# A change to a kernel

A Trainium2 kernel in raw Bass. Each change is traced through the code before it is run; then its result is given, and at the end why.

## The inputs

From the reference program:

~~~python
kernel_name = 'mk_gnn_preln_d1_gnn_r64_1d95f7'
_drawn_inputs = setup_inputs
def setup_inputs(seed: int=0):
    np.random.seed(seed)
    _w = jnp.asarray
    def _rec_inputs():
        import jax
        import jax.numpy as jnp
        _gk = jax.random.key(seed)
        x = -0.0009044 + 1 * jax.random.normal(jax.random.fold_in(_gk, 1), (100000, 32), jnp.float32)
        src = jax.random.randint(jax.random.fold_in(_gk, 2), (25000,), 0, 100000, jnp.int32)
        dst = jnp.minimum((100000 * jax.random.uniform(jax.random.fold_in(_gk, 3), (25000,)) ** 2.0).astype(jnp.int32), 99999)
        _o = jnp.argsort(dst, stable=True)
        src = src[_o]
        dst = dst[_o]
        edge_attr3_2x32 = -8.16379e-05 + 0.999858 * jax.random.normal(jax.random.fold_in(_gk, 12), (25000, 2, 32), jnp.float32)
        return (x, src, dst, edge_attr3_2x32)
    x, src, dst, edge_attr3_2x32 = _rec_inputs()
    def _L0_gnn_setup():
        import jax, jax.numpy as jnp
        import numpy as np
        N = 50000
        E = 25000
        H = 2
        F = 32
        IN = 32
        OUT = 32
        NEG_SLOPE = 0.2
        key = jax.random.key(seed)
        ks = jax.random.split(key, 11)
        s = 0.1
        return {'feat': jax.random.normal(ks[0], (N, IN), jnp.float32), 'r_feat': jax.random.normal(ks[1], (E, H, F), jnp.float32), 'src': jax.random.randint(ks[2], (E,), 0, N), 'dst': jax.random.randint(ks[3], (E,), 0, N), 'W1': jax.random.normal(ks[4], (IN, OUT), jnp.float32) * s, 'b1': jnp.zeros((OUT,), jnp.float32), 'W2s': jax.random.normal(ks[5], (IN, H * F), jnp.float32) * s, 'b2s': jnp.zeros((H * F,), jnp.float32), 'W2d': jax.random.normal(ks[6], (IN, H * F), jnp.float32) * s, 'b2d': jnp.zeros((H * F,), jnp.float32), 'attn': jax.random.normal(ks[7], (1, H, F), jnp.float32) * s}
    _L0_gnn_all = _L0_gnn_setup()
    _L0_gnn_in = {k: v for k, v in _L0_gnn_all.items() if k in ('W1', 'b1', 'W2s', 'b2s', 'W2d', 'b2d', 'attn')}
    del _L0_gnn_all
    return {'x': x, 'src': src, 'dst': dst, 'edge_attr3_2x32': edge_attr3_2x32, 'L0_gnn_W1': _L0_gnn_in['W1'], 'L0_gnn_b1': _L0_gnn_in['b1'], 'L0_gnn_W2s': _L0_gnn_in['W2s'], 'L0_gnn_b2s': _L0_gnn_in['b2s'], 'L0_gnn_W2d': _L0_gnn_in['W2d'], 'L0_gnn_b2d': _L0_gnn_in['b2d'], 'L0_gnn_attn': _L0_gnn_in['attn']}
def setup_inputs(seed=0):
    import zlib
    import numpy as np
    out = dict(_drawn_inputs(seed))
    spreads = {'L0_gnn_b1': (0.0, 0.1), 'L0_gnn_b2s': (0.0, 0.8), 'L0_gnn_b2d': (0.0, 0.8)}
    factors = {'edge_attr3_2x32': 8.0, 'L0_gnn_W2s': 8.0, 'L0_gnn_W2d': 8.0, 'L0_gnn_attn': 8.0}
    for name, (base, spread) in spreads.items():
        noise = np.random.default_rng([zlib.crc32(name.encode()), seed]).standard_normal(out[name].shape)
        drawn = base * np.exp(spread * noise) if base else spread * noise
        out[name] = jnp.asarray(drawn.astype(out[name].dtype))
    for name, factor in factors.items():
        out[name] = (out[name] * factor).astype(out[name].dtype)
    return out
~~~

## The kernel

This version passes the check below. Parts that the changes do not touch are left out, as marked.

~~~python
import concourse.bass as bass
from concourse import mybir
from contextlib import ExitStack
def gnn_kernel(nc, x, src, dst, edge_attr, W1, b1, W2s, b2s, W2d, b2d, attn, out):
    fp32, bf16, i32 = mybir.dt.float32, mybir.dt.bfloat16, mybir.dt.int32
    ALU, ACT, AX = mybir.AluOpType, mybir.ActivationFunctionType, mybir.AxisListType
    ds = bass.ds
    N, F = x.shape
    E, H, _ = edge_attr.shape
    HF = H * F
    P = 128
    G = P // F
    EPS, SLOPE = 1e-5, 0.2
    BIG = 1.5e38
    NOWHERE = 2 * N
    EP = 128
    C = -(-E // EP)
    CA = 64
    COLS = (CA, C - CA)
    COL0 = (0, CA)
    EDGE0 = (0, EP * CA)
    EXT0 = (0, CA + 2)
    CB = COLS[1]
    LASTROW = E - EDGE0[1] - (EP - 1) * CB
    PADS = CB - LASTROW
    EA = 112
    EARLY = 4
    SINGLE = 7
    SINGLE0 = C - SINGLE
    AT_ONCE = 4
    STORED = 4
    STORED_AT_ONCE = 6
    assert C % G == 0 and CA % G == 0 and 0 < LASTROW <= CB and EARLY <= G
    def block_cols(k):
        return slice(COL0[k], COL0[k] + COLS[k])
    def groups_of(c, sizes, total):
        out_ = []
        for n in sizes:
            out_.append((c, n))
            c += n
        assert sum(sizes) == total and all(n % G == 0 for n in sizes)
        return tuple(out_)
    def units_of(n):
        return tuple((c, min(2 * G, n - c)) for c in range(0, n, 2 * G))
    NC = 16
    GA = CA // NC
    GROUPS = groups_of(0, [NC] * GA, CA) + groups_of(CA, [NC] * (CB // NC - 1) + [12, CB % NC + 4], CB)
    NG = len(GROUPS)
    UNITS = [units_of(n) for _, n in GROUPS]
    FIRST = [sum(len(u) for u in UNITS[:g]) for g in range(NG + 1)]
# ... lines 51 to 58 left out
    def third_with(g):
        t = g - GA
        return t if 0 <= t < T3[0] else None
    def rows_before(g):
        return FIRST3[min(max(g - GA, 0), T3[0])]
    PIECE = 2500
    PIECES = E // PIECE
    KEY = 1 << 15
    assert PIECES * PIECE == E and EP * C < KEY
    PN = 125
    PA = 112
    NN = N // PN
    U = 4 * G
    MU = 4
    MN = MU * U
    NU = NN // U
    CHUNKS = tuple((u, min(MU, NU - u)) for u in range(0, NU, MU))
    M = len(CHUNKS)
    XB = 3
    assert N == PN * NN and NN == NU * U
    MBEFORE = 2
    assert M - MBEFORE <= NG - 2
    x_n = x.rearrange("(p n) f -> p n f", p=PN)
    out_n = out.rearrange("(p n) f -> p n f", p=PN)
    BIAS_STEPS = 9
    WEIGHT_DMAS = 16 * 7
    r_e = edge_attr.rearrange("e h f -> e (h f)")
    ctx = ExitStack()
    with ctx:
        def sb(name, shape, dt=fp32):
            return ctx.enter_context(nc.sbuf_tensor(name, shape, dt))
        def pb(name):
            return ctx.enter_context(nc.psum_tensor(name, [P, 512], fp32))
        def sem(name):
            return ctx.enter_context(nc.semaphore(name))
        def flat(v):
            return v.rearrange("p a b -> p (a b)")
        def over(v, w=F):
            return v.rearrange("p (a b) -> p a b", b=1).to_broadcast([*v.shape, w])
        ident = sb("ident", [P, P])
        w2s_blocks = sb("w2s_blocks", [P, G * HF])
        w2d_blocks = sb("w2d_blocks", [P, G * HF])
        w1_blocks = sb("w1_blocks", [P, G * F])
        w_all = [sb(f"w_all{i}", [P, w.shape[1]]) for i, w in enumerate((W2s, W2d, W1))]
        ones = sb("ones", [P, P], bf16)
        BIAS = {"b2s": (0, G * HF), "b2sd": (G * HF, 2 * G * HF), "b1": (2 * G * HF, 2 * G * HF + G * F)}
        NB = 2 * G * HF + G * F
        PARTS = (0, 32, 64)
        bias_parts = sb("bias_parts", [P, NB], bf16)
        attn_all = sb("attn_all", [P, HF])
        eps = sb("eps", [P, 1])
        ones_col = sb("ones_col", [P, 1])
        src_idx = sb("src_idx", [EP, C], i32)
        dst_idx = sb("dst_idx", [EP, C], i32)
        dst_ext = sb("dst_ext", [EP, C + 4], i32)
        dst_f = sb("dst_f", [EP, C + 4])
        cont = sb("cont", [EP, C])
        cnext = sb("cnext", [EP, C])
        last = sb("last", [EP, C])
        head = sb("head", [EP, C])
        tail_f = sb("tail_f", [EP, C])
        reset = sb("reset", [EP, C])
        reset_next = sb("reset_next", [EP, C])
        reset_head = sb("reset_head", [EP, C])
        reset_tail = sb("reset_tail", [EP, C])
        close = sb("close", [EP, C])
        cont_in = sb("cont_in", [EP, C])
        scat_idx = sb("scat_idx", [EP, C], i32)
        single_idx = sb("single_idx", [1, EP * SINGLE], i32)
        fix_f = sb("fix_f", [EP, 2])
        fix_idx = sb("fix_idx", [EP, 2], i32)
        whole = sb("whole", [EP, 4, F])
        whole_row = sb("whole_row", [F, 4, EP])
        reset_row = sb("reset_row", [F, 4, EP])
        border = sb("border", [EP, 1], i32)
        border_f = sb("border_f", [EP, 1])
        mask = sb("mask", [EP, CA])
        state = sb("state", [H, 6])
        downs = sb("downs", [EP, 1])
        unsorted = sb("unsorted", [1, 1], i32)
        er = sb("er", [EP, C, HF])
        ends = sb("ends", [EP, 2, C, F])
        base = ends[:, 1, :, :]
# ... lines 142 to 147 left out
        hte = [sb(f"hte{i}", [P, 4 * EP]) for i in (0, 1)]
# ... lines 149 to 170 left out
        fix_in = sb("fix_in", [EP, F])
        fix_t = sb("fix_t", [F, EP])
        fix_rows = [sb(f"fix_rows{k}", [EP, F]) for k in (0, 1)]
        col_place = sb("col_place", [EP, 1], i32)
        col_src = sb("col_src", [EP, 1], i32)
        col_dst = sb("col_dst", [EP, 1], i32)
        col_attr = sb("col_attr", [EP, HF])
        cont_f = [sb(f"cont_f{b}", [EP, F, max(N3)]) for b in (0, 1)]
        ut = sb("ut", [P, 2 * EP])
        xce_flat = xce[:].rearrange("p s c f -> p (s c f)")
        sqe_flat = sqe[:].rearrange("p s c f -> p (s c f)")
        bias = xce_flat[:, 0:NB]
        b2d_row = xce_flat[:, NB:NB + G * HF]
        bias_rest = sqe_flat[:, 0:NB]
        bias_part = flat(leak[:])[:, 0:3 * NB // 2].bitcast(bf16).rearrange("p (a b) -> p a b", a=3)
        ends_flat = ends[:].rearrange("p s c f -> p (s c f)")
        others = ends_flat[:, 0:PIECE].bitcast(i32)
        others_key = ends_flat[:, PIECE:2 * PIECE]
        others_no = ends_flat[:, 2 * PIECE:3 * PIECE]
# ... lines 190 to 195 left out
        def last_part(k):
            at, n = [COL0[k] * F], N3[k]
            def reuse(a, b):
                v = ends_flat[:, at[0]:at[0] + a * b].rearrange("p (a b) -> p a b", b=b)
                at[0] += a * b
                assert at[0] <= (COL0[k] + COLS[k]) * F
                return v
            return reuse(n * H, F), [reuse(F, n), reuse(F, n)], reuse(F, n), [reuse(n, F), reuse(n, F)]
        z, run_of, closed_of, run_t = zip(*(last_part(k) for k in (0, 1)))
        def f_by_c(v, n):
            return flat(v)[:, 0:F * n].rearrange("p (f c) -> p f c", c=n)
        def block_of(t):
            return (0, t) if t < T3[0] else (1, t - T3[0])
# ... lines 209 to 217 left out
        def in_psum(n, parts=EP):
            at = few[0]
            few[0] += n
            assert few[0] <= 512
            return ps_few[0:parts, at:at + n]
# ... lines 223 to 232 left out
        src_sorted = nc.dram_tensor("src_sorted", [EP * C, 1], i32, kind="Internal").ap()
        dst_sorted = nc.dram_tensor("dst_sorted", [EP * C, 1], i32, kind="Internal").ap()
        src_single = nc.dram_tensor("src_single", [EP * SINGLE, 1], i32, kind="Internal").ap()
        scat_single = nc.dram_tensor("scat_single", [EP * STORED, 1], i32, kind="Internal").ap()
        attr_sorted = nc.dram_tensor("attr_sorted", [EP * C, HF], fp32, kind="Internal").ap()
        s_src = [sem(f"s_src{k}") for k in (0, 1)]
# ... lines 239 to 242 left out
        s_w = sem("s_w")
        s_attr = [sem(f"s_attr{k}") for k in (0, 1)]
        s_ident = sem("s_ident")
        s_const = sem("s_const")
        s_blocks = sem("s_blocks")
        s_load = [sem(f"s_load{b}") for b in range(XB)]
        s_store = [sem(f"s_store{b}") for b in range(XB)]
        s_early = sem("s_early")
        s_sorted = sem("s_sorted")
        s_single = sem("s_single")
        s_single_idx = sem("s_single_idx")
        s_again = sem("s_again")
        s_flag0 = sem("s_flag0")
        s_downs = sem("s_downs")
        s_down = sem("s_down")
        s_flag = sem("s_flag")
        s_iota = sem("s_iota")
        s_others = sem("s_others")
        s_prep = sem("s_prep")
        s_differ = sem("s_differ")
        s_count = sem("s_count")
# ... lines 264 to 330 left out
        s_scat = sem("s_scat")
        s_single_scat = sem("s_single_scat")
# ... lines 333 to 348 left out
        def biased(which):
            c0, c1 = BIAS[which]
            return bias_parts[:, c0:c1]
        def rows_full(k):
            return ((0, EP, CA),) if k == 0 else ((0, EA, CB), (EA, EP - 1, CB), (EP - 1, EP, LASTROW))
        def gathered(g):
            c0, n = GROUPS[g]
            early = EARLY if g == 0 else 0
            single = SINGLE if g == NG - 1 else 0
            return 16 * (2 * (n - early) - single)
        IDX_DMAS = (1, 3 + (PADS > 0))
        def load_indices(engine, k, tile, of, done):
            c0 = COL0[k]
            for p0, p1, n in rows_full(k):
                e0 = EDGE0[k] + p0 * COLS[k]
                engine.dma_start(tile[p0:p1, c0:c0 + n],
                                 of[e0:e0 + (p1 - p0 - 1) * COLS[k] + n].rearrange("(p c) -> p c", c=n)).then_inc(done[k], 16)
            if k == 1 and PADS:
                engine.dma_start(tile[EP - 1:EP, C - PADS:C], of[0:PADS].rearrange("(p c) -> p c", p=1)).then_inc(done[k], 16)
        EXT_DMAS = 6
        def here_of(v, k):
            return v[:, EXT0[k] + 1:EXT0[k] + 1 + COLS[k]]
        def prev_of(v, k):
            return v[:, EXT0[k]:EXT0[k] + COLS[k]]
        def next_of(v, k):
            return v[:, EXT0[k] + 2:EXT0[k] + 2 + COLS[k]]
        def move(engine, m, out_of_x):
            u, n = CHUNKS[m]
            for p0, p1 in ((0, PA), (PA, PN)):
                here = xm[m % XB][p0:p1, 0:n * U, :]
                there = slice(u * U, (u + n) * U)
                if out_of_x:
                    engine.dma_start(here, x_n[p0:p1, there, :]).then_inc(s_load[m % XB], 16)
                else:
                    engine.dma_start(out_n[p0:p1, there, :], here).then_inc(s_store[m % XB], 16)
        block = ctx.enter_context(nc.Block(no_gpsimd_drain=True))
        @block.sync
        def _(sp):
            load_indices(sp, 0, dst_idx, dst, s_dst)
            sp.wait_ge(s_pads, 1)
            one_row = lambda a, b: dst[a:b].rearrange("(p c) -> p c", p=1)
            sp.dma_start(dst_ext[0:1, 1:CA + 2], one_row(0, CA + 1)).then_inc(s_ext, 16)
            for k, p0, p1 in ((0, 1, EA + 1), (0, EA + 1, EP), (1, 0, EA), (1, EA, EP - 1)):
                n = COLS[k]
                sp.dma_start(dst_ext[p0:p1, EXT0[k]:EXT0[k] + n + 2],
                             bass.AP(tensor=dst.tensor, offset=dst.offset + EDGE0[k] + p0 * n - 1, ap=[[n, p1 - p0], [1, n + 2]])
                             ).then_inc(s_ext, 16)
            sp.dma_start(dst_ext[EP - 1:EP, EXT0[1]:EXT0[1] + LASTROW + 1], one_row(E - LASTROW - 1, E)).then_inc(s_ext, 16)
            sp.dma_start(border[:], dst[EDGE0[1] - 1:EDGE0[1]].rearrange("(a c) -> a c", a=1).to_broadcast([EP, 1])
                         ).then_inc(s_border, 16)
            def load_attr(k):
                for p0, p1, n in rows_full(k):
                    e0 = EDGE0[k] + p0 * COLS[k]
                    sp.dma_start(er[p0:p1, COL0[k]:COL0[k] + n, :],
                                 r_e[e0:e0 + (p1 - p0 - 1) * COLS[k] + n, :].rearrange("(p c) j -> p c j", c=n)
                                 ).then_inc(s_attr[k], 16)
                if k == 1 and PADS:
                    sp.dma_start(er[EP - 1:EP, C - PADS:C, :], r_e[0:PADS, :].rearrange("(p c) j -> p c j", p=1)
                                 ).then_inc(s_attr[1], 16)
            sp.wait_ge(s_w, WEIGHT_DMAS)
            move(sp, 0, True)
            load_indices(sp, 1, dst_idx, dst, s_dst)
            load_attr(0)
            for m in range(1, XB):
                move(sp, m, True)
            load_attr(1)
            sp.wait_ge(s_single_idx, 32)
            for q in range(EP // AT_ONCE):
                n = AT_ONCE * SINGLE
                _, nodes = nc.values_load_multi_w_load_instructions(
                    single_idx[0:1, q * n:(q + 1) * n], engines=[mybir.EngineType.SP], min_val=0, max_val=N - 1,
                    skip_runtime_bounds_check_because="src has nodes of x")
                for i, v in enumerate(nodes):
                    p, j = q * AT_ONCE + i // SINGLE, SINGLE0 + i % SINGLE
                    sp.dma_start(ends[p:p + 1, 0, j, :], x[ds(v, 1), :]).then_inc(s_single, 16)
            sp.wait_ge(s_row, 1)
            sp.dma_start(scat_single.rearrange("(p c) w -> p (c w)", c=STORED), scat_idx[:, 0:STORED]).then_inc(s_single_idx, 16)
            sp.wait_ge(s_single_idx, 48)
            sp.dma_start(single_idx[0:1, 0:EP * STORED], scat_single.rearrange("(a p) w -> a (p w)", a=1)).then_inc(s_single_idx, 16)
            sp.wait_ge(s_single_idx, 64)
            for b in range(XB):
                sp.wait_ge(s_store[b], 32 * len(range(b, M, XB)))
            for p0 in range(0, EP, STORED_AT_ONCE):
                e0, e1 = p0 * STORED, min(p0 + STORED_AT_ONCE, EP) * STORED
                _, nodes = nc.values_load_multi_w_load_instructions(
                    single_idx[0:1, e0:e1], engines=[mybir.EngineType.SP], min_val=0, max_val=N - 1,
                    skip_runtime_bounds_check_because="a DMA to NOWHERE is skipped")
                for i, v in enumerate(nodes):
                    p, j = p0 + i // STORED, i % STORED
                    sp.dma_start(out[ds(v, 1), :], base[p:p + 1, j, :], bounds_check="skip_entire_dma").then_inc(s_single_scat, 16)
            sp.wait_ge(s_single_scat, 16 * EP * STORED)
        @block.gpsimd
        def _(pool):
            nc.gpsimd.memset(ident[:], 0.0).then_inc(s_ident, 1)
            pool.wait_ge(s_ident, 1)
            nc.gpsimd.affine_select(out=ident[:], in_=ident[:], compare_op=ALU.not_equal, fill=1.0, base=0,
                                    pattern=[[-1, P]], channel_multiplier=1).then_inc(s_ident, 1)
            def gather(j, done):
                for side, idx in ((0, src_idx), (1, dst_idx)):
                    if side == 0 and j >= SINGLE0:
                        continue
                    nc.gpsimd.indirect_dma_start(
                        ends[:, side, j, :], None, x,
                        bass.IndirectOffsetOnAxis(ap=idx[:, j:j + 1], axis=0)).then_inc(done, 16)
            pool.wait_ge(s_src[0], 16 * IDX_DMAS[0])
            pool.wait_ge(s_dst[0], 16 * IDX_DMAS[0])
            for j in range(EARLY):
                gather(j, s_early)
            pool.wait_ge(s_flag, 1)
            flag = pool.value_load(unsorted[0:1, 0:1], min_val=0, max_val=1)
            with pool.If(flag != 0):
                pool.wait_ge(s_early, 32 * EARLY)
                pool.wait_ge(s_src[1], 16 * IDX_DMAS[1])
                pool.wait_ge(s_dst[1], 16 * IDX_DMAS[1])
                for k in (0, 1):
                    nc.gpsimd.iota(iota_i[:, block_cols(k)], pattern=[[1, COLS[k]]], base=EDGE0[k], channel_multiplier=COLS[k]
                                   ).then_inc(s_iota, 1)
                nc.gpsimd.iota(iota_o, pattern=[[1, PIECE]], base=0, channel_multiplier=0).then_inc(s_iota, 1)
                with pool.Fori(0, PIECES) as j:
                    nc.gpsimd.dma_start(others, dst[ds(j * PIECE, PIECE)].rearrange("(a c) -> a c", a=1).to_broadcast([EP, PIECE])
                                        ).then_inc(s_others, 16)
                    pool.wait_ge(s_piece, j + 1)
                    pool.sem_inc(s_go, 1)
                with pool.Fori(0, C) as c:
                    pool.wait_ge(s_col, 4 * c + 4)
                    pool.sem_inc(s_go, 1)
                    for sorted_, col in ((src_sorted, col_src[:]), (dst_sorted, col_dst[:]), (attr_sorted, col_attr[:])):
                        nc.gpsimd.indirect_dma_start(sorted_, bass.IndirectOffsetOnAxis(ap=col_place[:], axis=0), col, None,
                                                     bounds_check=EP * C - 1, oob_is_err=False).then_inc(s_colscat, 16)
                pool.wait_ge(s_colscat, 3 * 16 * C)
                for k in (0, 1):
                    rows_of = lambda v: v[EDGE0[k]:EDGE0[k] + EP * COLS[k], :].rearrange("(p c) w -> p (c w)", p=EP)
                    nc.gpsimd.dma_start(src_idx[:, block_cols(k)], rows_of(src_sorted)).then_inc(s_reload, 16)
                    nc.gpsimd.dma_start(flat(er[:, block_cols(k), :]), rows_of(attr_sorted)).then_inc(s_reload, 16)
                one = lambda a, b: dst_sorted[a:b, :].rearrange("(p c) w -> p (c w)", p=1)
                nc.gpsimd.dma_start(dst_ext[0:1, 1:CA + 2], one(0, CA + 1)).then_inc(s_reload, 16)
                for k, p0 in ((0, 1), (1, 0)):
                    n = COLS[k]
                    nc.gpsimd.dma_start(dst_ext[p0:p0 + EP - 1, EXT0[k]:EXT0[k] + n + 2],
                                        bass.AP(tensor=dst_sorted.tensor, offset=dst_sorted.offset + EDGE0[k] + p0 * n - 1,
                                                ap=[[n, EP - 1], [1, n + 2]])).then_inc(s_reload, 16)
                nc.gpsimd.dma_start(dst_ext[EP - 1:EP, EXT0[1]:EXT0[1] + CB + 1], one(EP * C - CB - 1, EP * C)).then_inc(s_reload, 16)
                nc.gpsimd.dma_start(border[:], bass.AP(tensor=dst_sorted.tensor, offset=dst_sorted.offset + EDGE0[1] - 1,
                                                       ap=[[0, EP], [1, 1]])).then_inc(s_reload, 16)
                pool.wait_ge(s_resort, 2)
                for j in range(EARLY):
                    gather(j, s_again)
                pool.wait_ge(s_again, 32 * EARLY)
            for g, (c0, n) in enumerate(GROUPS):
                if g == GA:
                    pool.wait_ge(s_src[1], 16 * IDX_DMAS[1])
                    pool.wait_ge(s_dst[1], 16 * IDX_DMAS[1])
                for j in range(c0, c0 + n):
                    if j >= EARLY:
                        gather(j, s_gather[g])
            for b in range(XB):
                pool.wait_ge(s_store[b], 32 * len(range(b, M, XB)))
            def store_rows(idx, of):
                nc.gpsimd.indirect_dma_start(out, bass.IndirectOffsetOnAxis(ap=idx, axis=0), of, None,
                                             bounds_check=N - 1, oob_is_err=False).then_inc(s_scat, 16)
            for t, (c0, n) in enumerate(GROUPS3):
                k, _ = block_of(t)
                if t in (T0[1], NG3 - 1):
                    f = 0 if t == T0[1] else 1
                    pool.wait_ge(s_fixs, f + 1)
                    store_rows(fix_idx[:, f:f + 1], fix_rows[f][:])
                for i, (c, m) in enumerate(UNITS3[t]):
                    pool.wait_ge(s_row, FIRST3[t] + i + 1)
                    for j in range(max(c0 + c, STORED), c0 + c + m):
                        store_rows(scat_idx[:, j:j + 1], base[:, j, :])
            pool.wait_ge(s_scat, 16 * (C - STORED + 2))
        @block.scalar
        def _(act):
            load_indices(act, 0, src_idx, src, s_src)
            for dest, w in zip(w_all, (W2s, W2d, W1)):
                act.dma_start(dest[:], bass.AP(tensor=w.tensor, offset=w.offset, ap=[[0, G], [w.shape[1], F], [1, w.shape[1]]])
                              ).then_inc(s_w, 16)
            for dest, v in ((bias[:, 0:G * HF], b2s), (b2d_row, b2d), (bias[:, 2 * G * HF:NB], b1)):
                m = v.shape[0]
                act.dma_start(dest, bass.AP(tensor=v.tensor, offset=v.offset, ap=[[0, EP], [0, G], [1, m]])).then_inc(s_w, 16)
            act.dma_start(attn_all[:], attn.rearrange("a h f -> a (h f)").to_broadcast([P, HF])).then_inc(s_w, 16)
            load_indices(act, 1, src_idx, src, s_src)
            act.wait_ge(s_sorted, 1)
            act.wait_ge(s_src[1], 16 * IDX_DMAS[1])
            act.dma_start(src_single.rearrange("(p c) w -> p (c w)", c=SINGLE), src_idx[:, SINGLE0:C]).then_inc(s_single_idx, 16)
            act.wait_ge(s_single_idx, 16)
            act.dma_start(single_idx[0:1, 0:EP * SINGLE], src_single.rearrange("(a p) w -> a (p w)", a=1)).then_inc(s_single_idx, 16)
            act.wait_ge(s_const, 1)
            act.wait_ge(s_w, WEIGHT_DMAS)
            for dest, w in zip((w2s_blocks, w2d_blocks, w1_blocks), w_all):
                m = w.shape[1]
                for c in range(G):
                    nc.scalar.activation(dest[c * F:(c + 1) * F, c * m:(c + 1) * m], w[c * F:(c + 1) * F, :], ACT.Copy
                                         ).then_inc(s_blocks, 1)
            def node_square(m):
                n = CHUNKS[m][1] * U
                act.wait_ge(s_mcent, m + 1)
                nc.scalar.activation(sqm[:, 0:n, :], xcm[:, 0:n, :], ACT.Square).then_inc(s_msq, 1)
            def node_sqrt(m):
                n = CHUNKS[m][1] * U
                act.wait_ge(s_mvar, m + 1)
                nc.scalar.activation(stdm[:, 0:n], varm[:, 0:n], ACT.Sqrt, scale=1.0 / F, bias=eps[0:PN, :]).then_inc(s_mstd, 1)
            def node_relu(m):
                u0, n = CHUNKS[m]
                for u in range(u0, u0 + n):
                    act.wait_ge(s_tm, u + 1)
                    if u > 1:
                        act.wait_ge(s_om, u - 1)
                    nc.scalar.activation(htm[u % 2][:], ps_tm[:, 0:4 * PN], ACT.Relu).then_inc(s_htm, 1)
            def edge_relu(g, i):
                c, n = UNITS[g][i]
                q = FIRST[g] + i
                act.wait_ge(s_te, q + 1)
                if q > 1:
                    act.wait_ge(s_b, q - 1)
                nc.scalar.activation(hte[q % 2][:, 0:n // G * 2 * EP], ps_te[:, 0:n // G * 2 * EP], ACT.Relu).then_inc(s_hte, 1)
            def edge_small(g, i):
                c, n = UNITS[g][i]
                q = FIRST[g] + i
                act.wait_ge(s_s, q + 1)
                if q:
                    act.wait_ge(s_leak, q)
                nc.scalar.activation(small_s[:, 0:n * HF], ps_s[0:EP, 0:n * HF], ACT.Copy, scale=SLOPE).then_inc(s_small, 1)
            def node_store(m):
                act.wait_ge(s_done, CHUNKS[m][0] + CHUNKS[m][1])
                move(act, m, False)
            def node_load(m):
                act.wait_ge(s_store[m % XB], 32 * (m // XB))
                move(act, m, True)
# ... lines 578 to 585 left out
            def softmax_exp(k):
                for h in range(H):
                    act.wait_ge(s_less, H * k + h + 1)
                    p = prob[:, h, block_cols(k)]
                    nc.scalar.activation(p, p, ACT.Exp).then_inc(s_exp, 1)
            def third_exp(t):
                k, _ = block_of(t)
                c0, n = GROUPS3[t]
                if t > 1:
                    act.wait_ge(s_run, t - 1)
                nc.scalar.activation(
                    f_by_c(cont_f[t % 2][:], n),
                    cont_in[:, c0:c0 + n].rearrange("p (a c) -> p a c", a=1).to_broadcast([EP, F, n]),
                    ACT.Copy).then_inc(s_contf, 1)
                act.wait_ge(s_z, t + 1)
                nc.scalar.activation(z[k], z[k], ACT.Exp).then_inc(s_ez, 1)
            def third_rows(t):
                k, u = block_of(t)
                act.wait_ge(s_run, t + 1)
                if t > 1:
                    act.wait_ge(s_tu, FIRST3[t - 1])
                nc.scalar.activation(run_t[k][u % 2], run_of[k][u % 2].rearrange("p f c -> p c f"), ACT.Copy).then_inc(s_runt, 1)
                for i, (c, m) in enumerate(UNITS3[t]):
                    q = FIRST3[t] + i
                    act.wait_ge(s_tu, q + 1)
                    if q:
                        act.wait_ge(s_ou, q)
                    nc.scalar.activation(ut[:, 0:m // G * EP], ps_te[:, 0:m // G * EP], ACT.Copy).then_inc(s_ut, 1)
            for g, (c0, n) in enumerate(GROUPS):
                m = MBEFORE + g
                t = third_with(g)
                act.wait_ge(s_ecent, g + 1)
                nc.scalar.activation(sqe[:, :, 0:n, :], xce[:, :, 0:n, :], ACT.Square).then_inc(s_esq, 1)
                act.wait_ge(s_evar, g + 1)
                nc.scalar.activation(stde[:, 0:2 * n], vare[:, 0:2 * n], ACT.Sqrt, scale=1.0 / F, bias=eps[0:EP, :]).then_inc(s_estd, 1)
                if m - 1 < M:
                    node_store(m - 1)
                if m < M:
                    node_square(m)
                if t is not None:
                    third_exp(t)
                edge_relu(g, 0)
                if m < M:
                    node_sqrt(m)
                for i in range(1, len(UNITS[g])):
                    edge_relu(g, i)
                for i in range(len(UNITS[g])):
# ... lines 633 to 651 left out
        def _(pe):
            pe.wait_ge(s_downs, 1)
            nc.tensor.matmul(ps_te[0:1, 0:1], downs[:], ones_col[0:EP, :], start=True, stop=True).then_inc(s_down, 1)
            pe.wait_ge(s_ident, 2)
            def node_units(m):
                u0, n = CHUNKS[m]
                pe.wait_ge(s_mnorm, m + 1)
                def transposes(u):
                    if u > 0:
                        pe.wait_ge(s_htm, u)
                    for g in range(4):
                        a = (u - u0) * U + g * G
                        t = nc.tensor.transpose(ps_tm[:, g * PN:(g + 1) * PN], flat(xcm[:, a:a + G, :]), ident[0:PN, 0:PN])
                    t.then_inc(s_tm, 1)
# ... lines 666 to 686 left out
            def edge_transposes(g, i):
                c, n = UNITS[g][i]
                q = FIRST[g] + i
                if q:
                    pe.wait_ge(s_hte, q)
                for a in range(n // G):
                    for side in (0, 1):
                        o = 2 * a + side
                        t = nc.tensor.transpose(ps_te[:, o * EP:(o + 1) * EP],
                                                flat(xce[:, side, c + a * G:c + (a + 1) * G, :]), ident[0:EP, 0:EP])
                t.then_inc(s_te, 1)
            def softmax_rows(k):
                c0, c1 = COL0[k], COL0[k] + COLS[k] - 1
                for r, (left, right) in enumerate(((left_max, right_max), (left_sum, right_sum))):
                    e, w = 12 * k + 6 * r, 6 * k + 3 * r + 1
                    pe.wait_ge(s_ends, e + 2)
                    nc.tensor.transpose(ps_tm[0:H, 0:EP], fwd[:, :, c1], ident[0:EP, 0:EP]).then_inc(s_rowt, 1)
                    pe.wait_ge(s_ends, e + 4)
                    nc.tensor.transpose(ps_en[0:H, 0:EP], bwd[:, :, c0], ident[0:EP, 0:EP]).then_inc(s_rowt, 1)
                    pe.wait_ge(s_ends, e + 5)
                    nc.tensor.transpose(ps_s[0:EP, 0:H], left[0:H, 0:EP], ident[0:H, 0:H])
                    pe.wait_ge(s_ends, e + 6)
                    nc.tensor.transpose(ps_s[0:EP, H:2 * H], right[0:H, 1:EP + 1], ident[0:H, 0:H]).then_inc(s_rowt, 1)
            def third(t):
                k, u = block_of(t)
# ... lines 712 to 727 left out
            def fix(k):
                last_run = run_of[k][(T3[k] - 1) % 2][:, :, N3[k] - 1]
                nc.tensor.transpose(ps_tm[0:F, 0:EP], last_run, ident[0:EP, 0:EP]).then_inc(s_fixt, 1)
                pe.wait_ge(s_fix, 3 * k + 1)
                nc.tensor.transpose(ps_tm[0:EP, P:P + F], left_sum[:, 0:EP], ident[0:F, 0:F]).then_inc(s_fixt, 1)
                pe.wait_ge(s_fix, 3 * k + 2)
                nc.tensor.transpose(ps_tm[0:F, 2 * P:2 * P + EP], fix_in[:], ident[0:EP, 0:EP]).then_inc(s_fixt, 1)
                pe.wait_ge(s_fix, 3 * k + 3)
                nc.tensor.matmul(ps_tm[0:EP, 3 * P:3 * P + F], fix_t[:], w1_blocks[0:F, 0:F], start=True, stop=True).then_inc(s_fixt, 1)
            for g, (c0, n_all) in enumerate(GROUPS):
                if g == NG - 1:
# ... lines 739 to 741 left out
                for i, (c, n) in enumerate(UNITS[g]):
# ... lines 743 to 751 left out
                    def products(ps, m, which, factors):
                        for a in range(n // G):
                            o = ps[0:EP, a * G * m:(a + 1) * G * m]
                            nc.tensor.matmul(o, ones[:, 0:EP], biased(which), start=True, stop=False)
                            for f, (rows_t, w) in enumerate(factors):
                                mm = nc.tensor.matmul(o, rows_t[a], w[:], start=False, stop=f == len(factors) - 1)
                        return mm
                    products(ps_s, HF, "b2sd", ((hs, w2s_blocks), (hd, w2d_blocks))).then_inc(s_s, 1)
                    if q:
                        pe.wait_ge(s_er, q)
                    products(ps_en, HF, "b2s", ((hs, w2s_blocks),)).then_inc(s_en, 1)
                    if q:
                        pe.wait_ge(s_base, q)
# ... lines 765 to 778 left out
            pe.wait_ge(s_state, 5)
            nc.tensor.transpose(ps_s[0:EP, 0:H], right_max[0:H, 0:EP], ident[0:H, 0:H]).then_inc(s_kappa, 1)
            pe.wait_ge(s_bw, 1)
            for c in range(CA):
# ... lines 783 to 788 left out
        def _(dve):
            V = nc.vector
            V.memset(dst_ext[0:1, 0:1], NOWHERE)
            V.memset(dst_ext[96:EP, EXT0[1] + LASTROW:C + 4], NOWHERE).then_inc(s_pads, 1)
            V.memset(ones_col[:], 1.0)
            V.memset(eps[:], EPS)
# ... lines 795 to 809 left out
            dve.wait_ge(s_down, 1)
            V.tensor_scalar(unsorted[:], ps_te[0:1, 0:1], 1.0, None, ALU.min).then_inc(s_flag, 1)
            dve.wait_ge(s_flag, 1)
            flag = dve.value_load(unsorted[0:1, 0:1], min_val=0, max_val=1)
            with dve.If(flag != 0):
                for k in (0, 1):
                    dve.wait_ge(s_attr[k], 16 * IDX_DMAS[k])
                dve.wait_ge(s_border, 16)
                dve.wait_ge(s_iota, 3)
# ... lines 819 to 830 left out
                with V.Fori(0, PIECES) as j:
                    dve.wait_ge(s_others, 16 * j + 16)
                    V.tensor_scalar(others_key, others, float(KEY), None, ALU.mult).then_inc(s_prep, 1)
                    with V.Fori(0, C) as c:
                        dve.wait_ge(s_prep, len(prep) + 1 + 2 * j)
# ... lines 836 to 838 left out
                        V.tensor_scalar(differ, differ, own_no[:, ds(c, 1)], None, ALU.is_lt, ALU.add,
                                        accum_out=smaller[:, ds(c, 1)]).then_inc(s_count, 1)
                        dve.wait_ge(s_count, j * C + c + 1)
                    V.tensor_tensor(place, place, smaller, ALU.add).then_inc(s_prep, 1)
                    dve.wait_ge(s_prep, len(prep) + 2 + 2 * j)
                    V.tensor_scalar(own_no, own_no, -float(PIECE), None, ALU.add).then_inc(s_piece, 1)
                    dve.wait_ge(s_piece, j + 1)
                V.tensor_copy(place_i, place).then_inc(s_place, 1)
                dve.wait_ge(s_place, 1)
                with V.Fori(0, C) as c:
                    for to, of in ((col_place, place_i), (col_src, src_idx), (col_dst, own_dst)):
                        V.tensor_copy(to[:], of[:, ds(c, 1)]).then_inc(s_col, 1)
                    V.tensor_copy(col_attr[:], er[:, ds(c, 1), :].rearrange("p a j -> p (a j)")).then_inc(s_col, 1)
                    dve.wait_ge(s_colscat, 48 * c + 48)
                dve.wait_ge(s_reload, 16 * 9)
                for k in (0, 1):
                    V.tensor_scalar(dst_idx[:, block_cols(k)], here_of(dst_ext, k), float(N - 1), None, ALU.min
                                    ).then_inc(s_resort, 1)
                dve.wait_ge(s_again, 32 * EARLY)
            count = [0]
            def step(ins):
                count[0] += 1
                ins.then_inc(s_setup, 1)
                dve.wait_ge(s_setup, count[0])
            dve.wait_ge(s_border, 16)
            V.tensor_copy(border_f[:], border[:]).then_inc(s_sorted, 1)
            dve.wait_ge(s_sorted, 1)
            step(V.tensor_copy(dst_f[:], dst_ext[:]))
            here, prev, following = ([of(dst_f, k) for k in (0, 1)] for of in (here_of, prev_of, next_of))
            real, keep, moved = reset[:], reset_head[:], reset_tail[:]
            both = [block_cols(k) for k in (0, 1)]
            step(V.tensor_scalar(mask[:], here[0], border_f[:], None, ALU.is_equal))
            for k, b in enumerate(both):
                step(V.tensor_scalar(real[:, b], here[k], float(N), None, ALU.is_lt))
# ... lines 873 to 877 left out
            for k, b in enumerate(both):
                step(V.tensor_tensor_scan(head[:, b], cont[:, b], cont[:, b], 1.0, ALU.mult, ALU.mult))
                step(V.tensor_tensor_scan(tail_f[:, b][:, ::-1], cnext[:, b][:, ::-1], cnext[:, b][:, ::-1], 1.0, ALU.mult, ALU.mult))
                c0, c1 = b.start, b.stop - 1
                V.tensor_copy(whole[:, 2 * k, :], head[:, c1:c1 + 1].to_broadcast([EP, F])).then_inc(s_whole, 1)
                V.tensor_copy(whole[:, 2 * k + 1, :], tail_f[:, c0:c0 + 1].to_broadcast([EP, F])).then_inc(s_whole, 1)
            step(V.tensor_copy(cont_in[:], cont[:]))
            for k, b in enumerate(both):
                step(V.memset(cont_in[:, b].rearrange("p (a c) -> p a c", c=N3[k])[:, :, 0], 0.0))
            step(V.tensor_tensor(close[:], last[:], head[:], ALU.mult))
            step(V.tensor_tensor(keep, last[:], close[:], ALU.subtract))
            for k, b in enumerate(both):
                step(V.scalar_tensor_tensor(moved[:, b], here[k], float(NOWHERE), keep[:, b], ALU.subtract, ALU.mult))
            step(V.tensor_scalar(scat_idx[:], moved, float(NOWHERE), None, ALU.add))
            for k, b in enumerate(both):
                step(V.scalar_tensor_tensor(moved[:, b], here[k], float(NOWHERE), close[:, b], ALU.subtract, ALU.mult))
                step(V.reduce_sum(fix_f[:, k:k + 1], moved[:, b], AX.X))
            step(V.tensor_scalar(fix_idx[:], fix_f[:], float(NOWHERE), None, ALU.add))
            step(V.tensor_scalar(reset[:], cont[:], -1.0, BIG, ALU.add, ALU.mult))
            step(V.tensor_scalar(reset_next[:], cnext[:], -1.0, BIG, ALU.add, ALU.mult))
            step(V.tensor_scalar(reset_head[:], head[:], -1.0, BIG, ALU.add, ALU.mult))
            step(V.tensor_scalar(reset_tail[:], tail_f[:], -1.0, BIG, ALU.add, ALU.mult))
            dve.wait_ge(s_rowt, 1)
            step(V.tensor_copy(whole_row[:].rearrange("f w p -> f (w p)"), ps_te[0:F, 0:4 * EP]))
            step(V.tensor_scalar(reset_row[:], whole_row[:], -1.0, BIG, ALU.add, ALU.mult))
            steps = [0]
            def split(ins):
                steps[0] += 1
                ins.then_inc(s_bias, 1)
                dve.wait_ge(s_bias, steps[0])
            dve.wait_ge(s_w, WEIGHT_DMAS)
            step(V.tensor_copy(attn_ps, attn_all[0:EP, :]))
            c0, c1 = BIAS["b2sd"]
# ... lines 911 to 935 left out
            def node_adds(m):
                u0, n = CHUNKS[m]
                for u in range(u0, u0 + n):
                    o = flat(xm[m % XB][:, (u - u0) * U:(u - u0 + 1) * U, :])
                    dve.wait_ge(s_om, u + 1)
                    V.tensor_tensor(o, ps_om[u % 2][0:PN, :], o, ALU.add).then_inc(s_done, 1)
                    yield
# ... lines 943 to 948 left out
            def edge_norm(g):
# ... lines 950 to 957 left out
                if g in (0, GA):
                    k = 0 if g == 0 else 1
                    dve.wait_ge(s_attr[k], 16 * IDX_DMAS[k])
                dve.wait_ge(s_gather[g], gathered(g))
                if g == NG - 1:
                    dve.wait_ge(s_single, 16 * EP * SINGLE)
                V.reduce_sum(by_side(sume), a, AX.X).then_inc(s_esum, 1)
                dve.wait_ge(s_esum, t)
# ... lines 966 to 975 left out
            def edge_unit(g, i):
                c, m = UNITS[g][i]
                q = FIRST[g] + i
                cols = slice(GROUPS[g][0] + c, GROUPS[g][0] + c + m)
                dve.wait_ge(s_small, q + 1)
                V.tensor_tensor(flat(leak[:, c:c + m, :]), ps_s[0:EP, 0:m * HF], small_s[:, 0:m * HF], ALU.max).then_inc(s_leak, 1)
                dve.wait_ge(s_en, q + 1)
                V.tensor_tensor(flat(er[:, cols, :]), ps_en[0:EP, 0:m * HF], flat(er[:, cols, :]), ALU.mult).then_inc(s_er, 1)
                dve.wait_ge(s_b, q + 1)
                V.tensor_tensor(flat(base[:, cols, :]), ps_b[0:EP, 0:m * F], flat(base[:, cols, :]), ALU.add).then_inc(s_base, 1)
            def edge_score(g, i):
                c, m = UNITS[g][i]
# ... lines 988 to 1004 left out
            def softmax(k):
                cols, n = block_cols(k), COLS[k]
                dve.wait_ge(s_score, FIRST[(GA, NG)[k]])
                def less(h):
                    dve.wait_ge(s_right, 2 * H * k + h + 1)
                    V.tensor_tensor(prob[:, h, cols], score[:, h, cols], full[:, h, cols], ALU.subtract).then_inc(s_less, 1)
                if k:
                    step(V.tensor_copy(left_max[0:H, 0:1], left_max[0:H, EP:EP + 1]))
                for r, (values, first, from_before, from_behind, from_left, from_right, row_flags, left, right, op, row_op) in enumerate((
# ... lines 1014 to 1049 left out
                    if r == 0:
                        less(H - 1)
                        if k:
                            V.tensor_tensor(state[:, 1:2], left_max[0:H, 0:1], right_max[0:H, 0:1], ALU.max).then_inc(s_between, 1)
                            dve.wait_ge(s_between, 1)
                            V.tensor_tensor(state[:, 2:3], left_max[0:H, 0:1], state[:, 1:2], ALU.subtract).then_inc(s_between, 1)
# ... lines 1056 to 1130 left out
            def fix(k):
                dve.wait_ge(s_fixt, 4 * k + 1)
                V.tensor_tensor_scan(left_sum[:, 1:EP + 1], whole_row[:, 2 * k, :], ps_tm[0:F, 0:EP],
                                     left_sum[:, 0:1] if k else 0.0, ALU.mult, ALU.add).then_inc(s_fix, 1)
                dve.wait_ge(s_fixt, 4 * k + 2)
                dve.wait_ge(s_fsum, T0[k] + T3[k])
                V.tensor_tensor(fix_in[:], ps_tm[0:EP, P:P + F], closed_sum[:, k, :], ALU.add).then_inc(s_fix, 1)
                dve.wait_ge(s_fixt, 4 * k + 3)
                V.tensor_copy(fix_t[:], ps_tm[0:F, 2 * P:2 * P + EP]).then_inc(s_fix, 1)
                dve.wait_ge(s_fixt, 4 * k + 4)
                V.tensor_tensor(fix_rows[k][:], ps_tm[0:EP, 3 * P:3 * P + F], fix_base[:, k, :], ALU.add).then_inc(s_fixs, 1)
# ... lines 1142 to 1176 left out
            def share(ins):
                shares[0] += 1
                ins.then_inc(s_state, 1)
                dve.wait_ge(s_state, shares[0])
# ... lines 1181 to 1205 left out
_INS = ["x", "src", "dst", "edge_attr3_2x32", "L0_gnn_W1", "L0_gnn_b1", "L0_gnn_W2s", "L0_gnn_b2s",
        "L0_gnn_W2d", "L0_gnn_b2d", "L0_gnn_attn"]
def kernel(**inputs):
# ... lines 1209 to 1214 left out
    for name in _INS:
        a = _np.ascontiguousarray(inputs[name])
        arrays[f"in_{name}_dram"] = a
        args.append(nc.dram_tensor(f"in_{name}_dram", a.shape, _mybir.dt.from_np(a.dtype), kind="ExternalInput").ap())
    shape = inputs["x"].shape
    out = nc.dram_tensor("out_0_dram", shape, _mybir.dt.float32, kind="ExternalOutput").ap()
# ... lines 1221 to 1224 left out
~~~

## The check

Each version is built for the chip and then run in the instruction-level simulator with its race detector on. The run must end, and the outputs must be finite and agree with the reference within bounds. A version can fail by a data race, a semaphore race, a deadlock, NaN or inf, wrong values, a read of memory that it has not written, or a refusal by the build. The simulator fills memory that was never written with NaN and refuses most reads of bytes that still belong to an earlier tile.

## Change 1, to the kernel above

~~~diff
--- before.py
+++ after.py
@@ -25,11 +25,13 @@
     PADS = CB - LASTROW
     EA = 112
     EARLY = 4
-    SINGLE = 7
+    SINGLE = 8
     SINGLE0 = C - SINGLE
-    AT_ONCE = 4
-    STORED = 4
-    STORED_AT_ONCE = 6
+    AT_ONCE = 32
+    STORED = 5
+    STORED_AT_ONCE = 32
+    ROW_BYTES = 4 * F
+    POOL0 = STORED
     assert C % G == 0 and CA % G == 0 and 0 < LASTROW <= CB and EARLY <= G
     def block_cols(k):
         return slice(COL0[k], COL0[k] + COLS[k])
@@ -78,6 +80,9 @@
     assert N == PN * NN and NN == NU * U
     MBEFORE = 2
     assert M - MBEFORE <= NG - 2
+    u8 = mybir.dt.uint8
+    x_bytes = x.rearrange("n f -> (n f)").bitcast(u8)
+    out_bytes = out.rearrange("n f -> (n f)").bitcast(u8)
     x_n = x.rearrange("(p n) f -> p n f", p=PN)
     out_n = out.rearrange("(p n) f -> p n f", p=PN)
     BIAS_STEPS = 9
@@ -99,13 +104,11 @@
         w2s_blocks = sb("w2s_blocks", [P, G * HF])
         w2d_blocks = sb("w2d_blocks", [P, G * HF])
         w1_blocks = sb("w1_blocks", [P, G * F])
-        w_all = [sb(f"w_all{i}", [P, w.shape[1]]) for i, w in enumerate((W2s, W2d, W1))]
         ones = sb("ones", [P, P], bf16)
         BIAS = {"b2s": (0, G * HF), "b2sd": (G * HF, 2 * G * HF), "b1": (2 * G * HF, 2 * G * HF + G * F)}
         NB = 2 * G * HF + G * F
         PARTS = (0, 32, 64)
         bias_parts = sb("bias_parts", [P, NB], bf16)
-        attn_all = sb("attn_all", [P, HF])
         eps = sb("eps", [P, 1])
         ones_col = sb("ones_col", [P, 1])
         src_idx = sb("src_idx", [EP, C], i32)
@@ -125,6 +128,8 @@
         cont_in = sb("cont_in", [EP, C])
         scat_idx = sb("scat_idx", [EP, C], i32)
         single_idx = sb("single_idx", [1, EP * SINGLE], i32)
+        src_far = sb("src_far", [EP, SINGLE], i32)
+        scat_far = sb("scat_far", [EP, POOL0], i32)
         fix_f = sb("fix_f", [EP, 2])
         fix_idx = sb("fix_idx", [EP, 2], i32)
         whole = sb("whole", [EP, 4, F])
@@ -177,6 +182,8 @@
         col_attr = sb("col_attr", [EP, HF])
         cont_f = [sb(f"cont_f{b}", [EP, F, max(N3)]) for b in (0, 1)]
         ut = sb("ut", [P, 2 * EP])
+        w_all = [hte[0][:, a:b] for a, b in ((0, HF), (HF, 2 * HF), (2 * HF, 2 * HF + F))]
+        attn_all = hte[0][:, 2 * HF + F:3 * HF + F]
         xce_flat = xce[:].rearrange("p s c f -> p (s c f)")
         sqe_flat = sqe[:].rearrange("p s c f -> p (s c f)")
         bias = xce_flat[:, 0:NB]
@@ -251,6 +258,7 @@
         s_sorted = sem("s_sorted")
         s_single = sem("s_single")
         s_single_idx = sem("s_single_idx")
+        s_far = sem("s_far")
         s_again = sem("s_again")
         s_flag0 = sem("s_flag0")
         s_downs = sem("s_downs")
@@ -413,29 +421,30 @@
                 move(sp, m, True)
             load_attr(1)
             sp.wait_ge(s_single_idx, 32)
-            for q in range(EP // AT_ONCE):
-                n = AT_ONCE * SINGLE
+            for e0 in range(0, EP * SINGLE, AT_ONCE):
+                e1 = min(e0 + AT_ONCE, EP * SINGLE)
                 _, nodes = nc.values_load_multi_w_load_instructions(
-                    single_idx[0:1, q * n:(q + 1) * n], engines=[mybir.EngineType.SP], min_val=0, max_val=N - 1,
+                    single_idx[0:1, e0:e1], engines=[mybir.EngineType.SP], min_val=0, max_val=(N - 1) * ROW_BYTES,
                     skip_runtime_bounds_check_because="src has nodes of x")
-                for i, v in enumerate(nodes):
-                    p, j = q * AT_ONCE + i // SINGLE, SINGLE0 + i % SINGLE
-                    sp.dma_start(ends[p:p + 1, 0, j, :], x[ds(v, 1), :]).then_inc(s_single, 16)
+                for e, v in enumerate(nodes, e0):
+                    p, j = e // SINGLE, SINGLE0 + e % SINGLE
+                    sp.dma_start(ends[p:p + 1, 0, j, :].bitcast(u8), x_bytes[ds(v, ROW_BYTES)]).then_inc(s_single, 16)
             sp.wait_ge(s_row, 1)
-            sp.dma_start(scat_single.rearrange("(p c) w -> p (c w)", c=STORED), scat_idx[:, 0:STORED]).then_inc(s_single_idx, 16)
+            sp.dma_start(scat_single.rearrange("(p c) w -> p (c w)", c=STORED), scat_far[:, 0:STORED]).then_inc(s_single_idx, 16)
             sp.wait_ge(s_single_idx, 48)
             sp.dma_start(single_idx[0:1, 0:EP * STORED], scat_single.rearrange("(a p) w -> a (p w)", a=1)).then_inc(s_single_idx, 16)
             sp.wait_ge(s_single_idx, 64)
             for b in range(XB):
                 sp.wait_ge(s_store[b], 32 * len(range(b, M, XB)))
-            for p0 in range(0, EP, STORED_AT_ONCE):
-                e0, e1 = p0 * STORED, min(p0 + STORED_AT_ONCE, EP) * STORED
+            for e0 in range(0, EP * STORED, STORED_AT_ONCE):
+                e1 = min(e0 + STORED_AT_ONCE, EP * STORED)
                 _, nodes = nc.values_load_multi_w_load_instructions(
-                    single_idx[0:1, e0:e1], engines=[mybir.EngineType.SP], min_val=0, max_val=N - 1,
+                    single_idx[0:1, e0:e1], engines=[mybir.EngineType.SP], min_val=0, max_val=(N - 1) * ROW_BYTES,
                     skip_runtime_bounds_check_because="a DMA to NOWHERE is skipped")
-                for i, v in enumerate(nodes):
-                    p, j = p0 + i // STORED, i % STORED
-                    sp.dma_start(out[ds(v, 1), :], base[p:p + 1, j, :], bounds_check="skip_entire_dma").then_inc(s_single_scat, 16)
+                for e, v in enumerate(nodes, e0):
+                    p, j = e // STORED, e % STORED
+                    sp.dma_start(out_bytes[ds(v, ROW_BYTES)], base[p:p + 1, j, :].bitcast(u8), bounds_check="skip_entire_dma"
+                                 ).then_inc(s_single_scat, 16)
             sp.wait_ge(s_single_scat, 16 * EP * STORED)
         @block.gpsimd
         def _(pool):
@@ -514,23 +523,22 @@
                     store_rows(fix_idx[:, f:f + 1], fix_rows[f][:])
                 for i, (c, m) in enumerate(UNITS3[t]):
                     pool.wait_ge(s_row, FIRST3[t] + i + 1)
-                    for j in range(max(c0 + c, STORED), c0 + c + m):
+                    for j in range(max(c0 + c, POOL0), c0 + c + m):
                         store_rows(scat_idx[:, j:j + 1], base[:, j, :])
-            pool.wait_ge(s_scat, 16 * (C - STORED + 2))
+            pool.wait_ge(s_scat, 16 * (C - POOL0 + 2))
         @block.scalar
         def _(act):
             load_indices(act, 0, src_idx, src, s_src)
             for dest, w in zip(w_all, (W2s, W2d, W1)):
-                act.dma_start(dest[:], bass.AP(tensor=w.tensor, offset=w.offset, ap=[[0, G], [w.shape[1], F], [1, w.shape[1]]])
+                act.dma_start(dest, bass.AP(tensor=w.tensor, offset=w.offset, ap=[[0, G], [w.shape[1], F], [1, w.shape[1]]])
                               ).then_inc(s_w, 16)
             for dest, v in ((bias[:, 0:G * HF], b2s), (b2d_row, b2d), (bias[:, 2 * G * HF:NB], b1)):
                 m = v.shape[0]
                 act.dma_start(dest, bass.AP(tensor=v.tensor, offset=v.offset, ap=[[0, EP], [0, G], [1, m]])).then_inc(s_w, 16)
-            act.dma_start(attn_all[:], attn.rearrange("a h f -> a (h f)").to_broadcast([P, HF])).then_inc(s_w, 16)
+            act.dma_start(attn_all, attn.rearrange("a h f -> a (h f)").to_broadcast([P, HF])).then_inc(s_w, 16)
             load_indices(act, 1, src_idx, src, s_src)
-            act.wait_ge(s_sorted, 1)
-            act.wait_ge(s_src[1], 16 * IDX_DMAS[1])
-            act.dma_start(src_single.rearrange("(p c) w -> p (c w)", c=SINGLE), src_idx[:, SINGLE0:C]).then_inc(s_single_idx, 16)
+            act.wait_ge(s_far, 1)
+            act.dma_start(src_single.rearrange("(p c) w -> p (c w)", c=SINGLE), src_far[:]).then_inc(s_single_idx, 16)
             act.wait_ge(s_single_idx, 16)
             act.dma_start(single_idx[0:1, 0:EP * SINGLE], src_single.rearrange("(a p) w -> a (p w)", a=1)).then_inc(s_single_idx, 16)
             act.wait_ge(s_const, 1)
@@ -614,13 +622,14 @@
             for g, (c0, n) in enumerate(GROUPS):
                 m = MBEFORE + g
                 t = third_with(g)
+                if m == M:
+                    node_store(m - 1)
                 act.wait_ge(s_ecent, g + 1)
                 nc.scalar.activation(sqe[:, :, 0:n, :], xce[:, :, 0:n, :], ACT.Square).then_inc(s_esq, 1)
                 act.wait_ge(s_evar, g + 1)
                 nc.scalar.activation(stde[:, 0:2 * n], vare[:, 0:2 * n], ACT.Sqrt, scale=1.0 / F, bias=eps[0:EP, :]).then_inc(s_estd, 1)
-                if m - 1 < M:
+                if m < M:
                     node_store(m - 1)
-                if m < M:
                     node_square(m)
                 if t is not None:
                     third_exp(t)
@@ -860,6 +869,8 @@
                 count[0] += 1
                 ins.then_inc(s_setup, 1)
                 dve.wait_ge(s_setup, count[0])
+            dve.wait_ge(s_src[1], 16 * IDX_DMAS[1])
+            V.tensor_scalar(src_far[:], src_idx[:, SINGLE0:C], float(ROW_BYTES), None, ALU.mult).then_inc(s_far, 1)
             dve.wait_ge(s_border, 16)
             V.tensor_copy(border_f[:], border[:]).then_inc(s_sorted, 1)
             dve.wait_ge(s_sorted, 1)
@@ -889,6 +900,7 @@
             for k, b in enumerate(both):
                 step(V.scalar_tensor_tensor(moved[:, b], here[k], float(NOWHERE), keep[:, b], ALU.subtract, ALU.mult))
             step(V.tensor_scalar(scat_idx[:], moved, float(NOWHERE), None, ALU.add))
+            step(V.tensor_scalar(scat_far[:], moved[:, 0:POOL0], float(NOWHERE), float(ROW_BYTES), ALU.add, ALU.mult))
             for k, b in enumerate(both):
                 step(V.scalar_tensor_tensor(moved[:, b], here[k], float(NOWHERE), close[:, b], ALU.subtract, ALU.mult))
                 step(V.reduce_sum(fix_f[:, k:k + 1], moved[:, b], AX.X))
~~~

### Trace

1. Diff, hunk by hunk.
 - Constants: `SINGLE` 7→8, `AT_ONCE` 4 rows→32 values, `STORED` 4→5, `STORED_AT_ONCE` 6 rows→32 values; new `ROW_BYTES`, `POOL0`.
 - `x_bytes`, `out_bytes`: flat byte views of DRAM.
 - `w_all` and `attn_all` lose their tensors and become slices of `hte[0]`.
 - New tensors `src_far`, `scat_far`; new semaphore `s_far`.
 - SP: single-row loads and stores use byte offsets; loops run over values.
 - Pool: stores start at `POOL0`; the final `s_scat` count changes.
 - Act: weight DMA destinations; `s_far` replaces `s_sorted` and `s_src[1]`.
 - Act loop: the last `node_store` moves ahead of `s_ecent`.
 - DVE: a wait on `s_src[1]`, a write of `src_far`, a write of `scat_far`.

2. Sizes. E=25000, EP=128, C=196, CA=64, CB=132, LASTROW=44, PADS=88. Groups: four of 16, seven of 16, then 12 and 8, so NG=13 and the last group is columns 188..195. SINGLE0=188, so all eight source columns of that group come from SP. `gathered(12)` = 16*(16-8) = 128, and Pool issues exactly eight destination gathers there. The counts agree.

3. Does SP cover all single rows? `e0` runs 0, 32, ..., 992. Trip 0: e=0 gives p=0, j=188; e=31 gives p=3, j=195. Middle trip e0=512: p=64, j=188. Last e=1023: p=127, j=195. `s_single` reaches 16*1024=16384, which DVE waits for through `16 * EP * SINGLE`. The old count was 14336; no printed limit lies between. `single_idx` holds 1024 values, so no slice leaves it.

4. Do 32 loaded values exceed the registers? The old calls held 28 and 24. The Trainium skill does not say how many registers SP has. Byte offsets drop the multiply by a row size, so fewer temporaries are needed. This remains a small build risk.

5. Byte views. `ends[p:p + 1, 0, j, :].bitcast(u8)` is [1,128] and `x_bytes[ds(v, ROW_BYTES)]` is [128]. Does the rank difference matter? `dest` of [128,64] already takes a three-dimensional source `[[0, G], [w.shape[1], F], ...]`, so equal element counts are accepted. A width-changing bitcast already exists in `bias_part`. The largest offset 99999*128+128 = 12,800,000 is exactly the view's length. Both sides have one dtype, so the HWDGE queue performs no cast.

6. Is `src_far` exact? The engine computes in fp32, which the Trainium skill's page on VectorE calls exact for integers below 2^24. 99999*128 = 12,799,872 is below that. `scat_far` is `(moved + 200000) * 128`; NOWHERE gives 25,600,000, above 2^24, but it is 200000 times a power of two and so exactly representable. It lies past `out_bytes`, so `skip_entire_dma` skips it as before.

7. Who writes `src_far` first? DVE waits `s_src[1]` for 16*4, then writes it with `then_inc(s_far, 1)`; Act's DMA waits `s_far`. The four block-1 loads have no wait before them on Act, so no cycle arises. In the unsorted branch the reload is over before (`dve.wait_ge(s_reload, 16 * 9)`). Ordering closes.
 The SP writes into `ends` columns 188..195 could meet `others_no`, which spans floats 5000..7499 against 6016..6271. They start after `s_far`, which follows the whole `If`, so it closes too.

8. `scat_far` is written after `scat_idx` and before `moved` is overwritten; `step` waits each time. SP reads it after `s_row` reaches 1, which DVE raises much later in its program. Does one `s_row` cover five columns? The definition of `UNITS3` is left out. `ut` is `2 * EP` wide with `m // G * EP` used, allowing m=8. `last_part` needs 224n ≤ 2048 floats, so n is at most 9; eight columns fits, and `units_of` would give the first unit 0..7. The double-width `ut` and the eight or so third slots (`third_with` has g-4 up to 8) point to eight.

9. Stores: e=0 is p=0, j=0; e=320 is p=64, j=0; e=639 is p=127, j=4. Twenty trips, total 16*640, matching the last wait. Pool starts at 5 and makes 191 stores plus two fixes, 193 = C-5+2. No column is skipped or doubled. The second use of `single_idx` still follows the loads on SP, and `s_single_idx` still goes 16, 32, 48, 64.

10. `hte[0]` is 512 wide; slices are 0:64, 64:128, 128:160, 160:224, disjoint. First reads: Act and DVE both wait `s_w` for 112. Can `edge_relu(0, 0)` overwrite them early? It follows the block copies on Act; it also waits `s_te`, which needs PE transposes of `xce` normalised by DVE. DVE copied `attn_all` under `step`, before that. `xce` itself already holds the biases under the same chain. The sliced APs support `w[c * F:(c + 1) * F, :]` and `w.shape`. Aliases of `hte` in left-out lines cannot be judged.

11. Moved store. N gives NN=800, NU=50, M=13. With m=2+g, `m == M` at g=11: `node_store(12)` now waits `s_done` ≥ 50 before Act squares group 11. Could DVE need `s_esq` of group 11 first? Chunk 12 is squared at g=10, and its sqrt is issued there as well. At g=11 no node work remains for Act. If DVE finishes `node_adds(12)` within its iteration 10, the wait is met; if the adds follow `edge_norm(11)`, Act and DVE block each other. The DVE main loop is left out, so this stays open. The store of chunk m-1 one iteration after its square fits adds ending in iteration m-2. Coverage is unchanged: g=0..10 store chunks 1..11, g=11 stores 12, and `XB` waits count the same.

12. Extra `step` shifts later `s_setup` values by one; printed waits on it are only inside `step`, computed from `count`. Space shrinks: 896 bytes freed, 564 added.

13. Weighing: no printed line yields a fault. The riskiest new access is the reuse of `hte[0]`, closed by `act.wait_ge(s_te, q + 1)` behind DVE's setup. The main remaining danger is a deadlock from the moved `node_store`, then a build refusal over registers. The forecast is a pass.

Verdict before the run: it passes the check (chance of passing: 75 in 100).

### Result

The version passed the check.

## Why change 1 passed

A near version deadlocked:

~~~text
DeadlockException: Deadlock detected!
simulate(): machine quiescent with 22 timeline(s) still parked — deadlock:
  core 0 I-10979: parked on SemWait { wait: SyncWait { sync_type: semaphore, id: 157, ant_name: Some("s_gather11"), wait_mode: sem_ge_imm, wait_value: Some(384), wait_reg: None }, receive_overhead_ns: 7 }
  core 0 I-11582: parked on SemWait { wait: SyncWait { sync_type: semaphore, id: 97, ant_name: Some("barrier_Pool_Activation_PE_DVE_SP_release"), wait_mode: sem_ge_imm, wait_value: Some(1), wait_reg: None }, receive_overhead_ns: 0 }
[cut]
~~~

From that version to this one:

~~~diff
--- before.py
+++ after.py
@@ -26,5 +26,5 @@
     EA = 112
     EARLY = 4
-    SINGLE = 9
+    SINGLE = 8
     SINGLE0 = C - SINGLE
     AT_ONCE = 32
~~~

The easiest place to break is the border between the last two gather groups. `groups_of` ends with `[12, CB % NC + 4]`. With CB=132 and NC=16 the last sizes are 12 and 8: group 11 holds columns 176..187 and group 12 holds 188..195.

Pool skips a source gather wherever `j >= SINGLE0`, by column. The wait on DVE subtracts by group: `single = SINGLE if g == NG - 1 else 0`. The two agree only while every skipped column lies in the last group, so SINGLE must not exceed 8. This rule comes from the code.

With `SINGLE = 8`, `SINGLE0` is 188 and group 12 gets 16*(16-8)=128, as awaited.

The near version has `SINGLE = 9`, so `SINGLE0` is 187. Column 187 belongs to group 11, whose source gather is skipped there. `s_gather[11]` then stops at 16*23=368, while `gathered(11)` asks for 16*24=384. The message shows exactly this wait: `s_gather11`, value 384. The later barrier park is likely only a consequence.

The earlier passing kernel, with `SINGLE = 7`, also kept its skipped columns 189..195 inside group 12.

On a chip. No chip run of this version is shown, and a pass in the simulator leaves that open.

The trace in hindsight. The forecast was right. Step 2 decided it: it placed group 12 at columns 188..195, set SINGLE0 to 188, and matched 128 awaited with eight destination gathers. It did not state that eight is the largest value allowed.

Step 8 inferred the first unit's eight columns from sizes because `UNITS3` is left out. Step 11 left the moved `node_store` open because the DVE main loop is left out. Step 4 left the load of 32 values open. The pass settles the build with 32 values and shows no deadlock from the moved store in the simulator.

To carry over. When a change moves columns from one queue to another by a column threshold, check that the threshold stays inside the group whose semaphore wait was reduced, and count the increments of the neighbouring group as well.
